# A change to a kernel

A Trainium2 kernel in Tile for eight cores. Each change is traced through the code before it is run; then its result is given, and at the end why.

## The inputs

From the reference program:

~~~python
kernel_name = 'mk_seq_postln_d1_jaxref_r4_73cf97'
~~~

The reference program's inputs, by name, type and shape, before any split over the cores:

~~~text
L0_attn_hidden_states: bfloat16 [2, 1024, 512]
L0_attn_Wq: bfloat16 [512, 2048]
L0_attn_Wk: bfloat16 [512, 2048]
L0_attn_Wv: bfloat16 [512, 2048]
L0_attn_Wo: bfloat16 [2048, 512]
L0_ffn_w_router: bfloat16 [512]
L0_ffn_wq: bfloat16 [512, 2048]
L0_ffn_bq: bfloat16 [2048]
L0_ffn_wk: bfloat16 [512, 1024]
L0_ffn_bk: bfloat16 [1024]
L0_ffn_wv: bfloat16 [512, 1024]
L0_ffn_bv: bfloat16 [1024]
L0_ffn_wo: bfloat16 [2048, 512]
L0_ffn_w_gate: bfloat16 [512, 2048]
L0_ffn_w_up: bfloat16 [512, 2048]
L0_ffn_w_down: bfloat16 [2048, 512]
L0_ffn_ln1_w: bfloat16 [512]
L0_ffn_ln2_w: bfloat16 [512]
~~~

## The kernel

This version passes the check below.

~~~python
import numpy as np
import concourse.bass as bass
from concourse import mybir
BF = mybir.dt.bfloat16
F16 = mybir.dt.float16
F32 = mybir.dt.float32
U32 = mybir.dt.uint32
ACT = mybir.ActivationFunctionType
ALU = mybir.AluOpType
AX = mybir.AxisListType
ALL = ("core_a", "core_b", "hbm")
def input_shard_spec():
    return {
        "L0_attn_Wq": (None, ALL),
        "L0_attn_Wk": (None, ALL),
        "L0_attn_Wv": (None, ALL),
        "L0_ffn_wq": (None, ALL),
        "L0_ffn_bq": (ALL,),
        "L0_ffn_wk": (None, ALL),
        "L0_ffn_bk": (ALL,),
        "L0_ffn_wv": (None, ALL),
        "L0_ffn_bv": (ALL,),
    }
def _tables():
    pos = np.arange(1024, dtype=np.float32)
    inv = (1.0 / 10000.0 ** (np.arange(0, 128, 2, dtype=np.float32) / np.float32(128))).astype(np.float32)
    ang = (pos[:, None] * inv[None, :]).astype(np.float32)
    cs = np.concatenate([np.cos(ang)] * 2 + [np.sin(ang)] * 2, axis=1).reshape(8, 128, 256)
    tok = (np.arange(8)[:, None, None] * 128 + np.arange(128)[None, :, None] + np.array([0, 1024])[None, None, :])
    r, q = np.arange(8)[:, None], np.arange(8)[None, :]
    thr = np.where(q < r, 1e-37, np.where(q == r, -3e38, 0.0)).astype(np.float32)
    thr = np.broadcast_to(thr[:, None, :], (8, 128, 8)).copy()
    own = np.where(np.arange(128)[:, None] < np.arange(128)[None, :], 1e-37, 0.0)
    return cs.astype(np.float16), tok.astype(np.float16), thr, own
def kernel(tc, ins, outs):
    import ml_dtypes
    nc = tc.nc
    out = outs[0]
    x = ins["L0_attn_hidden_states"]
    G8 = [list(range(8))]
    SC = 128.0 ** -0.5
    cs_np, tok_np, thr_np, own_np = _tables()
    cs_d = nc.inline_tensor(cs_np, name="cs_table")
    tok_d = nc.inline_tensor(tok_np, name="tok_table")
    thr_d = nc.inline_tensor(thr_np, name="thr_table")
    thro_d = nc.inline_tensor(own_np.astype(ml_dtypes.bfloat16), name="own_table")
    eye = np.eye(128, dtype=np.float32)
    eyeb_d = nc.inline_tensor(eye.astype(ml_dtypes.bfloat16), name="eye_bf")
    eyeh_d = nc.inline_tensor(eye.astype(np.float16), name="eye_h")
    eyef_d = nc.inline_tensor(eye, name="eye_f")
    iota_d = nc.inline_tensor(np.broadcast_to(np.arange(128, dtype=np.float16), (128, 128)).copy(), name="iota_f")
    corner = np.zeros((128, 384), np.float32)
    corner[64:, 0:64] = -1e30
    corner[:64, 320:384] = -1e30
    corner_d = nc.inline_tensor(corner.astype(ml_dtypes.bfloat16), name="corner")
    neg_d = nc.inline_tensor((eye * -1e30).astype(ml_dtypes.bfloat16), name="neg_eye")
    selm = np.zeros((128, 2, 128), np.float16)
    selm[0, 0, :] = 1.0
    selm[1:3, 1, :] = 1.0
    selm_d = nc.inline_tensor(selm, name="selm")
    nc.scalar.preload_act_table_set("natural_log_exp_and_others")
    with tc.sbuf_pool(name="w", bufs=1) as wp, tc.psum_pool(name="ps", bufs=2) as pp:
        pid = nc.sync.partition_id()
        def load(shape, dt, name, src, eng=None):
            t = wp.tile(shape, dt, name=name)
            (eng or nc.sync).dma_start(out=t[:], in_=src)
            return t
        idle = wp.tile([128, 512], BF, name="idle", tag="to0")
        nc.vector.memset(idle[:], 0.0)
        xx = wp.tile([128, 8192], BF, name="xx", tag="big")
        x0 = xx[:, 0:4096].rearrange("p (t d) -> p t d", d=512)
        xT0 = xx[:, 4096:8192].rearrange("p (k t) -> p k t", t=1024)
        x0v = x[0, :, :].rearrange("(t p) d -> p t d", p=128)
        nc.sync.dma_start(out=x0[:, 0:2, :], in_=x0v[:, 0:2, :])
        eyeb = load([128, 128], BF, "eyeb", eyeb_d[:, :])
        wqkv = [wp.tile([128, 4, 256], BF, name=f"w{nm}_sb") for nm in "qkv"]
        def loadw(i, eng):
            nm = ("L0_attn_Wq", "L0_attn_Wk", "L0_attn_Wv")[i]
            eng.dma_start(out=wqkv[i][:], in_=ins[nm].rearrange("(k p) n -> p k n", p=128))
        nc.sync.dma_start(out=x0[:, 2:4, :], in_=x0v[:, 2:4, :])
        loadw(0, nc.sync)
        loadw(1, nc.sync)
        nc.sync.dma_start(out=x0[:, 4:6, :], in_=x0v[:, 4:6, :])
        nc.sync.dma_start(out=x0[:, 6:8, :], in_=x0v[:, 6:8, :])
        loadw(2, nc.sync)
        cornerb = load([128, 384], BF, "cornerb", corner_d[:, :])
        nege = load([128, 128], BF, "nege", neg_d[:, :])
        eyeh = load([128, 128], F16, "eyeh", eyeh_d[:, :])
        xr = load([128, 2, 512], BF, "xr", x[:, bass.ds(pid * 128, 128), :].rearrange("b p d -> p b d"))
        cst = load([128, 256], F16, "cst", cs_d[bass.ds(pid, 1), :, :].rearrange("a p d -> (a p) d"))
        tok = load([128, 2], F16, "tok", tok_d[bass.ds(pid, 1), :, :].rearrange("a p d -> (a p) d"))
        wo_sb = wp.tile([128, 16, 512], BF, name="wo_sb")
        thr = load([128, 8], F32, "thr", thr_d[bass.ds(pid, 1), :, :].rearrange("a p r -> (a p) r"))
        thro = load([128, 128], BF, "thro", thro_d[:, :])
        eyef = load([128, 128], F32, "eyef", eyef_d[:, :])
        iota = load([128, 128], F16, "iota", iota_d[:, :])
        selt = load([128, 2, 128], F16, "selt", selm_d[:, :, :])
        wr = load([128, 512], BF, "wr", ins["L0_ffn_w_router"][:].partition_broadcast(128))
        ln_bf = wp.tile([128, 2, 4], BF, name="ln_bf")
        nc.sync.dma_start(out=ln_bf[:, 0, :], in_=ins["L0_ffn_ln1_w"].rearrange("(k p) -> p k", p=128))
        nc.sync.dma_start(out=ln_bf[:, 1, :], in_=ins["L0_ffn_ln2_w"].rearrange("(k p) -> p k", p=128))
        fin_w = wp.tile([128, 4, 512], BF, name="fin_w", tag="t4")
        nc.sync.dma_start(out=fin_w[:, :, 0:256], in_=ins["L0_ffn_wq"].rearrange("(k p) n -> p k n", p=128))
        nc.sync.dma_start(out=fin_w[:, :, 256:384], in_=ins["L0_ffn_wk"].rearrange("(k p) n -> p k n", p=128))
        nc.sync.dma_start(out=fin_w[:, :, 384:512], in_=ins["L0_ffn_wv"].rearrange("(k p) n -> p k n", p=128))
        bias_r = wp.tile([1, 384], BF, name="bias_r")
        nc.sync.dma_start(out=bias_r[:, 0:256], in_=ins["L0_ffn_bq"][:].unsqueeze(0))
        nc.sync.dma_start(out=bias_r[:, 256:384], in_=ins["L0_ffn_bk"][:].unsqueeze(0))
        bv_bf = wp.tile([128, 1], BF, name="bv_bf")
        nc.sync.dma_start(out=bv_bf[:], in_=ins["L0_ffn_bv"].rearrange("(h p) -> p h", p=128))
        fwo_sb = wp.tile([128, 16, 512], BF, name="fwo_sb")
        wg_sb = wp.tile([128, 4, 2048], BF, name="wg_sb")
        wd_sb = wp.tile([128, 16, 512], BF, name="wd_sb")
        def pieces(dst, nm, pat):
            src = ins[nm].rearrange(pat, p=128)
            n = dst.shape[1] // 4
            return [(dst[:, n * i : n * (i + 1), :], src[:, n * i : n * (i + 1), :]) for i in range(4)]
        bulk = pieces(wo_sb, "L0_attn_Wo", "(h p) n -> p h n") + pieces(fwo_sb, "L0_ffn_wo", "(h p) n -> p h n")
        bulk += pieces(wg_sb, "L0_ffn_w_gate", "(k p) n -> p k n") + pieces(wd_sb, "L0_ffn_w_down", "(h p) n -> p h n")
        def wait_for(d, inst):
            tc.add_manual_dep(
                d.ins,
                inst.ins.name,
                mybir.DependencyInfo(mybir.DependencyClass.Sync, mybir.DependencyReason.DATA),
                reason="bulk transfers leave the queues free for the exchanges",
            )
        def load_after(inst, n):
            for _ in range(n):
                dst, src = bulk.pop(0)
                wait_for(nc.sync.dma_start(out=dst, in_=src), inst)
        def behind(inst, prev):
            if prev is not None:
                tc.add_manual_dep(
                    inst.ins,
                    prev.ins.name,
                    mybir.DependencyInfo(mybir.DependencyClass.NoSync, mybir.DependencyReason.DATA),
                    reason="issue order",
                )
        ones_f = wp.tile([128, 128], F32, name="ones_f")
        nc.gpsimd.memset(ones_f[:], 1.0)
        ones_h = wp.tile([128, 1], F16, name="ones_h")
        nc.gpsimd.memset(ones_h[:], 1.0)
        mean_h = wp.tile([128, 128], F16, name="mean_h")
        nc.gpsimd.memset(mean_h[:], 1.0 / 512.0)
        eps5 = wp.tile([128, 1], F32, name="eps5")
        nc.gpsimd.memset(eps5[:], 1e-5)
        epsq = wp.tile([128, 1], F32, name="epsq")
        nc.gpsimd.memset(epsq[:], 0.25e-5)
        eps6 = wp.tile([128, 1], F32, name="eps6")
        nc.gpsimd.memset(eps6[:], 1e-6)
        ext = wp.tile([128, 2, 128], F16, name="ext")
        nc.gpsimd.memset(ext[:], 0.0)
        nc.gpsimd.tensor_copy(ext[:, :, 0], tok[:])
        ln_f = wp.tile([128, 2, 4], F32, name="ln_f")
        nc.gpsimd.tensor_copy(ln_f[:], ln_bf[:])
        bv_f = wp.tile([128, 1], F32, name="bv_f")
        nc.gpsimd.tensor_copy(bv_f[:], bv_bf[:])
        w7 = wp.tile([128, 4, 640], F16, name="w7")
        lnq = wp.tile([128, 4], F32, name="lnq")
        nc.gpsimd.tensor_scalar_mul(lnq[:], ln_f[:, 0, :], SC)
        for k in range(4):
            nc.gpsimd.tensor_scalar_mul(w7[:, k, 0:256], fin_w[:, k, 0:256], lnq[:, k : k + 1])
            nc.gpsimd.tensor_scalar_mul(w7[:, k, 256:384], fin_w[:, k, 256:384], ln_f[:, 0, k : k + 1])
            nc.gpsimd.tensor_scalar_mul(w7[:, k, 512:640], fin_w[:, k, 384:512], ln_f[:, 0, k : k + 1])
        nc.gpsimd.tensor_scalar_mul(w7[:, :, 384:448], w7[:, :, 320:384], -1.0)
        nc.gpsimd.tensor_copy(w7[:, :, 448:512], w7[:, :, 256:320])
        brow = wp.tile([128, 512], F16, name="brow")
        nc.gpsimd.memset(brow[:], 0.0)
        nc.gpsimd.tensor_scalar_mul(brow[0:1, 0:256], bias_r[:, 0:256], SC)
        nc.gpsimd.tensor_copy(brow[0:1, 256:384], bias_r[:, 256:384])
        nc.gpsimd.tensor_scalar_mul(brow[0:1, 384:448], brow[0:1, 320:384], -1.0)
        nc.gpsimd.tensor_copy(brow[0:1, 448:512], brow[0:1, 256:320])
        wsum = wp.tile([128, 1], F32, name="wsum")
        minus = wp.tile([128, 1], F16, name="minus")
        nc.gpsimd.tensor_scalar_mul(minus[:], eyeh[:, 0:1], -1.0)
        xT1 = wp.tile([128, 8, 4, 128], BF, name="xT1")
        rh = [[wp.tile([128, 8, 128], F16, name=f"rh{b}{h}") for h in range(2)] for b in range(2)]
        sall = [wp.tile([128, 8, 1], F32, name=f"sall{b}") for b in range(2)]
        rx = [wp.tile([128, 8, 64], F16, name=f"rx{b}") for b in range(2)]
        rxe = [wp.tile([128, 8, 48], F16, name=f"rxe{b}") for b in range(2)]
        hall = [wp.tile([128, 8, 64], F16, name=f"hall{b}") for b in range(2)]
        call = [wp.tile([128, 8, 96], F16, name=f"call{b}") for b in range(2)]
        ra = wp.tile([128, 8, 2, 2, 16], F16, name="ra")
        tall = [wp.tile([128, 8, 512], BF, name=f"tall{b}") for b in range(2)]
        fin_all = wp.tile([128, 2, 512], BF, name="fin_all")
        idx_all = wp.tile([128, 2], F32, name="idx_all")
        def ps(tag, shape, dt=F32):
            return pp.tile(shape, dt, name=f"ps_{tag}", tag=tag)
        shared = [xT1[:], fin_all[:], idx_all[:], ra[:]]
        for b in range(2):
            shared += [rh[b][0][:], rh[b][1][:], sall[b][:], rx[b][:], rxe[b][:], hall[b][:], call[b][:], tall[b][:]]
        with tc.collective(replica_groups=G8, shared_outs=shared, sems=20) as cc:
            sems = list(cc.sems)
            order = tc.manual_schedule(engines={mybir.EngineType.PE, mybir.EngineType.DVE, mybir.EngineType.Activation})
            order.__enter__()
            def exchange(dst, src, **kw):
                s = sems.pop()
                n = cc.remote_dma_broadcast_einops(dst, src, remote_sem=s, **kw)
                sent = cc.last_trigger
                cc.wait_inc(s, n, acquire=[dst])
                return sent
            def allgather(dst, src, pat="R p f -> S p R f", **kw):
                return exchange(dst, src, repeat=pat, **kw)
            def alltoall(dst, src):
                return exchange(dst, src, rearrange="R p S f -> S p R f")
            def xpose(t):
                pt = ps("A" if t % 2 else "B", [128, 4, 128], BF)
                for k in range(4):
                    nc.tensor.transpose(pt[:, k, :], x0[:, t, k * 128 : (k + 1) * 128], eyeb[:])
                if t % 2:
                    nc.scalar.activation(xT0[:, :, t * 128 : (t + 1) * 128], pt[:], ACT.Copy)
                else:
                    nc.vector.tensor_copy(xT0[:, :, t * 128 : (t + 1) * 128], pt[:])
            QT = [[wp.tile([128, 1024], F16, name=f"QT{b}{h}", tag=f"QT{h}") for h in range(2)] for b in range(2)]
            KT = [[wp.tile([128, 1024], F16, name=f"KT{b}{h}", tag=f"KT{h}") for h in range(2)] for b in range(2)]
            V = [wp.tile([128, 8, 256], F16, name=f"V{b}") for b in range(2)]
            def xcols(b, k, t0, t1):
                if b == 0:
                    return xT0[:, k, t0 * 128 : t1 * 128]
                return xT1[:, t0:t1, k, :] if t1 - t0 > 1 else xT1[:, t0, k, :]
            def proj(dst, w_sb, b, h, scale, c, gate=None):
                pq = ps("A", [128, 512])
                for k in range(4):
                    m = nc.tensor.matmul(pq[:], w_sb[:, k, h * 128 : (h + 1) * 128], xcols(b, k, 4 * c, 4 * c + 4), start=(k == 0), stop=(k == 3))
                    if k == 0:
                        behind(m, gate)
                nc.scalar.activation(dst[:, c * 512 : (c + 1) * 512], pq[:], ACT.Copy, scale=scale)
            def projV(b, t2, gate=None):
                pv = ps("A", [128, 2, 256])
                for u in range(2):
                    for k in range(4):
                        t = 2 * t2 + u
                        m = nc.tensor.matmul(pv[:, u, :], xcols(b, k, t, t + 1), wqkv[2][:, k, :], start=(k == 0), stop=(k == 3))
                        if u == 0 and k == 0:
                            behind(m, gate)
                nc.scalar.activation(V[b][:, 2 * t2 : 2 * t2 + 2, :], pv[:], ACT.Copy)
            def warm(n, tag="A", cols=512, src=None):
                w = ps(tag, [128, 512])
                src = wo_sb[:, 0, :] if src is None else src
                for _ in range(n):
                    nc.tensor.matmul(w[:, 0:cols], src[:, 0:128], src[:, 0:cols], start=True, stop=True)
            class Pair:
                pass
            def scores(b, h, i0):
                o = Pair()
                o.b, o.h, o.i0, o.rng, o.p, o.sm = b, h, i0, [], [], []
                banks = []
                for i in (i0, i0 + 1):
                    lo, hi = max(0, i - 1), min(7, i + 1)
                    n = hi - lo + 1
                    off = lo - (i - 1)
                    o.rng.append((i, lo, n, off))
                    s = ps("S", [128, 384])
                    banks.append(s)
                    a, e = off * 128, (off + n) * 128
                    nc.tensor.matmul(s[:, a:e], QT[b][h][:, i * 128 : (i + 1) * 128], KT[b][h][:, lo * 128 : (hi + 1) * 128], start=True, stop=True)
                for (i, lo, n, off), s in zip(o.rng, banks):
                    a, e = off * 128, (off + n) * 128
                    nmx = wp.tile([128, 1], F32, name="nmx", bufs=4)
                    sn = wp.tile([128, 384], F32, name="sn", bufs=3)
                    nc.vector.tensor_tensor_reduce(sn[:, a:e], s[:, a:e], cornerb[:, a:e], -1.0, 3e38, ALU.add, ALU.min, nmx[:])
                    p = wp.tile([128, 384], F16, name="p", bufs=4)
                    sm = wp.tile([128, 1], F32, name="sm", bufs=4)
                    nc.scalar.activation(p[:, a:e], sn[:, a:e], ACT.Exp, bias=nmx[:], scale=-1.0, accum_out=sm[:])
                    o.p.append(p)
                    o.sm.append(sm)
                return o
            def normalise(o):
                for (i, lo, n, off), p, sm in zip(o.rng, o.p, o.sm):
                    a, e = off * 128, (off + n) * 128
                    rs = wp.tile([128, 1], F32, name="rs", bufs=4)
                    nc.vector.reciprocal(rs[:], sm[:])
                    nc.vector.tensor_scalar_mul(p[:, a:e], p[:, a:e], rs[:])
            def transposes(o):
                o.tp = ps("T", [128, 2, 384], F16)
                for (i, lo, n, off), p in zip(o.rng, o.p):
                    for c in range(n):
                        c0 = (off + c) * 128
                        o.last = nc.tensor.transpose(o.tp[:, i - o.i0, c0 : c0 + 128], p[:, c0 : c0 + 128], eyeh[:])
            def probs(o, eng):
                o.pT = wp.tile([128, 768], F16, name="pT", bufs=3)
                a = o.rng[0][3] * 128
                e = 384 + (o.rng[1][3] + o.rng[1][2]) * 128
                tpf = o.tp[:].rearrange("p u f -> p (u f)")
                if eng == "both":
                    nc.vector.tensor_copy(o.pT[:, a:384], tpf[:, a:384])
                    nc.scalar.activation(o.pT[:, 384:e], tpf[:, 384:e], ACT.Copy)
                elif eng == "dve":
                    nc.vector.tensor_copy(o.pT[:, a:e], tpf[:, a:e])
                else:
                    nc.scalar.activation(o.pT[:, a:e], tpf[:, a:e], ACT.Copy)
            def values(o, av):
                for i, lo, n, off in o.rng:
                    for c in range(n):
                        c0 = (i - o.i0) * 384 + (off + c) * 128
                        nc.tensor.matmul(av[:, (i % 4) * 128 : (i % 4 + 1) * 128], V[o.b][:, lo + c, o.h * 128 : (o.h + 1) * 128], o.pT[:, c0 : c0 + 128], start=(c == 0), stop=(c == n - 1))
            def Q(b, h, c):
                return lambda: proj(QT[b][h], wqkv[0], b, h, SC, c)
            def K(b, h, c):
                return lambda: proj(KT[b][h], wqkv[1], b, h, 1.0, c)
            def Vp(b, t2):
                return lambda: projV(b, t2)
            z = [wp.tile([128, 512], F16, name=f"z{b}") for b in range(2)]
            cr = [wp.tile([128, 1], F32, name=f"cr{b}") for b in range(2)]
            sc = [wp.tile([128, 1], F32, name=f"sc{b}") for b in range(2)]
            xsT = wp.tile([128, 4, 2, 16], F32, name="xsT")
            hown = wp.tile([128, 2, 64], F16, name="hown")
            cow = wp.tile([128, 2, 6, 16], F16, name="cow")
            qx = [wp.tile([128, 2, 2, 128], F16, name=f"qx{b}") for b in range(2)]
            kx = [wp.tile([128, 2, 2, 128], F16, name=f"kx{b}") for b in range(2)]
            ga = wp.tile([128, 8, 2, 2, 16], F16, name="ga")
            fv = [wp.tile([128, 128], F16, name=f"fv{b}") for b in range(2)]
            Y = [None, None]
            def wo_part(b, h, g0=0, g1=8):
                if h == 0 and g0 == 0:
                    Y[b] = ps("A", [128, 512])
                    nc.tensor.matmul(Y[b][:], eyeb[:], xr[:, b, :], start=True, stop=False)
                for g in range(g0, g1):
                    m = nc.tensor.matmul(Y[b][:], rh[b][h][:, g, :], wo_sb[:, 2 * g + h, :], start=False, stop=(h == 1 and g == 7))
                return m
            lnst = {}
            def score_stats(b):
                y = Y[b]
                st = wp.tile([128, 6], F32, name="st")
                mv = wp.tile([128, 2], F32, name="mv", bufs=2)
                nc.vector.bn_stats(st[:], y[:])
                nc.vector.bn_aggr(mv[:], st[:])
                rstd = wp.tile([128, 1], F32, name="rstd", bufs=2)
                nc.scalar.activation(rstd[:], mv[:, 1:2], ACT.Ln, bias=eps5[:])
                nc.scalar.activation(rstd[:], rstd[:], ACT.Exp, scale=-0.5)
                lnst[b] = mv, rstd
            def score_send(b):
                y, (mv, rstd) = Y[b], lnst[b]
                yw = wp.tile([128, 1], F32, name="yw")
                junk = wp.tile([128, 512], BF, name="junk", tag="sn", bufs=3)
                nc.vector.scalar_tensor_tensor(junk[:], y[:], 1.0, wr[:], ALU.mult, ALU.mult, accum_out=yw[:])
                t0 = wp.tile([128, 1], F32, name="t0")
                nc.vector.tensor_scalar(t0[:], mv[:, 0:1], wsum[:], yw[:], ALU.mult, ALU.subtract)
                nc.vector.scalar_tensor_tensor(sc[b][:], t0[:], -1.0, rstd[:], ALU.mult, ALU.mult)
                allgather(sall[b][:], sc[b][:])
            def score_rows(b):
                y, (mv, rstd) = Y[b], lnst[b]
                nmr = wp.tile([128, 1], F32, name="nmr")
                nc.vector.scalar_tensor_tensor(nmr[:], mv[:, 0:1], -1.0, rstd[:], ALU.mult, ALU.mult)
                nc.scalar.activation(z[b][:], y[:], ACT.Identity, bias=nmr[:], scale=rstd[:])
                nc.vector.tensor_copy(ext[:, b, 1:2], sc[b][:])
                nc.vector.tensor_sub(ext[:, b, 2:3], sc[b][:], ext[:, b, 1:2])
                nc.vector.tensor_scalar(cr[b][:], mv[:, 1:2], rstd[:], rstd[:], ALU.mult, ALU.mult)
                nc.scalar.activation(cr[b][:], cr[b][:], ACT.Ln, bias=epsq[:])
                nc.scalar.activation(cr[b][:], cr[b][:], ACT.Exp, scale=-0.5)
            tos = {}
            def make_rows(b):
                tos[b] = wp.tile([128, 512], BF, name="to", tag=f"to{b}")
                nc.scalar.activation(tos[b][:], z[b][:], ACT.Copy, scale=cr[b][:])
            def spread_rows(b):
                return allgather(tall[b][:], tos[b][:])
            def store_rows(b, inst):
                d = nc.sync.dma_start(out=out[b, :, :].rearrange("(r p) f -> p r f", p=128), in_=tall[b][:])
                wait_for(d, inst)
            srs = [wp.tile([128, 128], F32, name=f"srs{b}", tag="srs") for b in range(2)]
            gms = {}
            POOL_R = (6, 7)
            dgs = {}
            def own_diag(b):
                dgs[b] = wp.tile([128, 128], F32, name="dg", tag="sn", bufs=3)
                nc.vector.tensor_scalar_mul(dgs[b][:], eyef[:], sc[b][:])
            def own_row(b):
                srow = ps("B", [128, 128])
                nc.tensor.matmul(srow[:], ones_f[:], dgs[b][:], start=True, stop=True)
                nc.scalar.activation(srs[b][:], srow[:], ACT.Copy)
            def compare(b):
                gms[b] = wp.tile([128, 9, 128], F16, name="gm", tag="t4") if b == 0 else gms[0]
                gm = gms[b]
                nc.vector.scalar_tensor_tensor(gm[:, 8, :], srs[b][:], sc[b][:], thro[:], ALU.subtract, ALU.is_lt)
                for r in range(8):
                    eng = nc.gpsimd if r in POOL_R else nc.vector
                    gms["last"] = eng.tensor_scalar(gm[:, r, :], srs[b][:], sall[b][:, r, :], thr[:, r : r + 1], ALU.subtract, ALU.is_lt)
            sel = wp.tile([128, 128], F16, name="sel")
            def rank(b):
                rk = ps("B", [128, 1])
                for n, r in enumerate((8, 0, 1, 2, 3, 4, 5, 6, 7)):
                    nc.tensor.matmul(rk[:], gms[b][:, r, :], ones_h[:], start=(n == 0), stop=(n == 8))
                nc.vector.tensor_scalar(sel[:], iota[:], rk[:], None, ALU.is_equal)
            gxt = {}
            def gather_x(b):
                gxt[b] = gx_t = wp.tile([128, 896], F16, name="gx", tag=f"KT{b}")
                gx = gx_t[:, 0:512].rearrange("p (s k c) -> p s k c", s=8, k=4)
                for u in range(2):
                    g = ps("T", [128, 2, 128])
                    for k in (0, 1):
                        nc.tensor.matmul(g[:, k, :], z[b][:, (2 * u + k) * 128 : (2 * u + k + 1) * 128], sel[:], start=True, stop=True)
                    gv = g[:].rearrange("p k (s c) -> p s k c", c=16)
                    if u == 0 or b == 0:
                        nc.scalar.activation(gx[:, :, 2 * u : 2 * u + 2, :], gv, ACT.Copy)
                    else:
                        nc.vector.tensor_copy(gx[:, :, 2:4, :], gv)
                return alltoall(rx[b][:], gx.rearrange("p s k c -> p s (k c)"))
            def gather_e(b):
                ge = gxt[b][:, 512:896].rearrange("p (s k c) -> p s k c", s=8, k=3)
                g = ps("T", [128, 3, 128])
                for k, lhs in enumerate((ext[:, b, :], cst[:, 0:128], cst[:, 128:256])):
                    nc.tensor.matmul(g[:, k, :], lhs, sel[:], start=True, stop=True)
                gv = g[:].rearrange("p k (s c) -> p s k c", c=16)
                if b == 0:
                    nc.scalar.activation(ge, gv, ACT.Copy)
                else:
                    nc.vector.tensor_copy(ge, gv)
                alltoall(rxe[b][:], ge.rearrange("p s k c -> p s (k c)"))
            sqs = {}
            def own_slots(b):
                xs = ps("A", [128, 64])
                for r in range(8):
                    nc.tensor.matmul(xs[:], eyeh[:], rx[b][:, r, :], start=(r == 0), stop=(r == 7))
                nc.scalar.activation(hown[:, b, :], xs[:], ACT.Copy)
                allgather(hall[b][:], hown[:, b, :])
                sqs[b] = wp.tile([128, 64], F16, name="sqo")
                nc.scalar.activation(sqs[b][:], xs[:], ACT.Square)
            def own_rows(b):
                ms = ps("T", [128, 16])
                for k in range(4):
                    nc.tensor.matmul(ms[:], mean_h[:], sqs[b][:, k * 16 : (k + 1) * 16], start=(k == 0), stop=(k == 3))
                lnm = wp.tile([128, 16], F32, name="lnm")
                nc.scalar.activation(lnm[:], ms[:], ACT.Ln, bias=eps6[:])
                xe = ps("T", [128, 48])
                for r in range(8):
                    nc.tensor.matmul(xe[:], eyeh[:], rxe[b][:, r, :], start=(r == 0), stop=(r == 7))
                co = cow[:, b]
                rro = wp.tile([128, 16], F32, name="rro")
                nc.vector.tensor_copy(co[:, 5, :], xe[:, 0:16])
                nc.scalar.activation(rro[:], lnm[:], ACT.Exp, scale=-0.5)
                nc.scalar.activation(co[:, 3, :], lnm[:], ACT.Exp, scale=0.5)
                nc.scalar.activation(co[:, 4, :], lnm[:], ACT.Exp, scale=-0.5)
                nc.vector.tensor_mul(co[:, 0:2, :], xe[:, 16:48].rearrange("p (j c) -> p j c", c=16), rro[:].unsqueeze(1).broadcast_to([128, 2, 16]))
                nc.vector.scalar_tensor_tensor(co[:, 2, :], xe[:, 16:32], -1.0, rro[:], ALU.mult, ALU.mult)
                allgather(call[b][:], co.rearrange("p j c -> p (j c)"))
            mk = [wp.tile([128, 128], BF, name=f"mk{b}") for b in range(2)]
            class Qkv:
                def __init__(self, b):
                    self.b, self.H, self.C = b, hall[b], call[b]
                    self.nk = 128 * (b + 1)
                    self.res, self.rs, self.pT = {}, {}, {}
                def project(self, i0, i1):
                    if i0 == 0:
                        self.pq = ps("A" if self.b else "S", [128, 4, 128])
                    for i in range(i0, i1):
                        for k in range(4):
                            nc.tensor.matmul(self.pq[:, i, :], w7[:, k, i * 128 : (i + 1) * 128], self.H[:, :, k * 16 : (k + 1) * 16], start=(i == 0 and k == 0), stop=False)
                def start(self):
                    self.hT = wp.tile([128, 4, 128], F16, name="hT", bufs=2)
                    self.eT = wp.tile([128, 2, 128], F16, name="eT", bufs=2)
                    nc.scalar.activation(self.hT[:].rearrange("p k (r c) -> p k r c", c=16), self.H[:].rearrange("p r (k c) -> p k r c", c=16), ACT.Copy)
                def tokens(self, prev):
                    behind(nc.gpsimd.tensor_copy(self.eT[:].rearrange("p j (r c) -> p j r c", c=16), self.C[:, :, 64:96].rearrange("p r (j c) -> p j r c", c=16)), prev)
                def keys(self):
                    b = self.b
                    nc.tensor.matmul(pkey[:, b * 128 : (b + 1) * 128], selt[:, 0, :], self.eT[:, 1, :], start=True, stop=True)
                    nc.tensor.matmul(pkey[:, 256 + 2 * b : 257 + 2 * b], self.eT[:, 1, :], minus[:], start=True, stop=True)
                    nc.tensor.matmul(pkey[:, 257 + 2 * b : 258 + 2 * b], self.eT[:, 0, :], eyeh[:, 0:1], start=True, stop=True)
                def mask(self):
                    b = self.b
                    nc.scalar.activation(mk[b][:], pkey[:, b * 128 : (b + 1) * 128], ACT.Relu, bias=col[:, 2 * b : 2 * b + 1])
                def bias(self):
                    for i in range(4):
                        nc.tensor.matmul(self.pq[:, i, :], brow[:, i * 128 : (i + 1) * 128], self.C[:, :, 48:64], start=False, stop=(i == 3))
                def vals(self):
                    for k in range(4):
                        nc.tensor.matmul(pv[:, self.b, :], self.hT[:, k, :], w7[:, k, 512:640], start=(k == 0), stop=(k == 3))
                def vals_out(self):
                    nc.scalar.activation(fv[self.b][:], pv[:, self.b, :], ACT.Copy, scale=col[:, 2 * self.b + 1 : 2 * self.b + 2])
                def rope(self):
                    b = self.b
                    pk = self.pq[:, 2:4, :].rearrange("p i (r c) -> p i r c", c=16)
                    for j in range(2):
                        cs = self.C[:, :, j * 16 : (j + 2) * 16].rearrange("p r (j c) -> p j r c", c=16)
                        nc.vector.tensor_mul(kx[b][:, j].rearrange("p i (r c) -> p i r c", c=16), pk, cs)
                    cs = self.C[:, :, 0:32].rearrange("p r (j c) -> p j r c", c=16)
                    for h in range(2):
                        q = self.pq[:, h, :].rearrange("p (r c) -> p r c", c=16).unsqueeze(1).broadcast_to([128, 2, 8, 16])
                        nc.vector.tensor_mul(qx[b][:, h].rearrange("p j (r c) -> p j r c", c=16), q, cs)
                def score(self, h):
                    b, nk = self.b, self.nk
                    s = ps("A" if b else "S", [128, 256])
                    o = b * 128
                    for j in range(2):
                        for u in range(2):
                            nc.tensor.matmul(s[:, o : o + 128], qx[b][:, h, j, :], kx[b][:, j, u, :], start=(j == 0 and u == 0), stop=False)
                    if b == 1:
                        for j in range(2):
                            for u in range(2):
                                nc.tensor.matmul(s[:, 0:128], qx[b][:, h, j, :], kx[0][:, j, u, :], start=False, stop=False)
                    nc.tensor.matmul(s[:, o : o + 128], nege[:], mk[b][:], start=False, stop=True)
                    nmx = wp.tile([128, 1], F32, name="fnmx", bufs=4)
                    nc.vector.tensor_reduce(nmx[:], s[:, 0:nk], axis=AX.X, op=ALU.max, negate=True)
                    p = wp.tile([128, 256], F16, name="fp", bufs=4)
                    sm = wp.tile([128, 1], F32, name="fsm", bufs=4)
                    nc.scalar.activation(p[:, 0:nk], s[:, 0:nk], ACT.Exp, bias=nmx[:], accum_out=sm[:])
                    self.res[h] = (p, sm)
                def inverse(self, h):
                    self.rs[h] = wp.tile([128, 1], F32, name="frs", bufs=4)
                    nc.vector.reciprocal(self.rs[h][:], self.res[h][1][:])
                def norm(self, h):
                    p, sm = self.res[h]
                    nc.vector.tensor_scalar_mul(p[:, 0 : self.nk], p[:, 0 : self.nk], self.rs[h][:])
                def turn(self, h0, h1, eng):
                    b, nk = self.b, self.nk
                    tp = ps("T", [128, (h1 - h0) * nk], F16)
                    self.pT[h0] = wp.tile([128, 256], F16, name="fpT", bufs=4)
                    for c in range(b + 1):
                        for h in range(h0, h1):
                            o = (c * (h1 - h0) + h - h0) * 128
                            nc.tensor.transpose(tp[:, o : o + 128], self.res[h][0][:, c * 128 : (c + 1) * 128], eyeh[:])
                    if eng == "act":
                        nc.scalar.activation(self.pT[h0][:], tp[:], ACT.Copy)
                    else:
                        nc.vector.tensor_copy(self.pT[h0][:], tp[:])
                def av(self, h0, h1, tag, eng):
                    b, n = self.b, (h1 - h0) * 128
                    av = ps(tag, [128, n])
                    for c in range(b + 1):
                        nc.tensor.matmul(av[:], fv[c][:], self.pT[h0][:, c * n : (c + 1) * n], start=(c == 0), stop=(c == b))
                    gv = ga[:, :, b, h0:h1, :]
                    avv = av[:].rearrange("p (h s c) -> p s h c", s=8, c=16)
                    if eng == "act":
                        nc.scalar.activation(gv, avv, ACT.Identity, bias=bv_f[:])
                    else:
                        nc.vector.tensor_scalar_add(gv, avv, bv_f[:])
            slots = [(b, h, i0) for b in range(2) for h in range(2) for i0 in (0, 2, 4, 6)]
            warm(11, "S", 256, idle[:])
            for t in range(4):
                xpose(t)
            warm(3, "S", 256, idle[:])
            Q(0, 0, 0)()
            K(0, 0, 0)()
            for t in range(4, 8):
                xpose(t)
            o = {0: scores(*slots[0])}
            Q(0, 0, 1)()
            K(0, 0, 1)()
            normalise(o[0])
            pt = ps("T", [128, 4, 128], BF)
            for k in range(4):
                nc.tensor.transpose(pt[:, k, :], xr[:, 1, k * 128 : (k + 1) * 128], eyeb[:])
            xT1o = wp.tile([128, 512], BF, name="xT1o", tag="to0")
            ev = nc.vector.tensor_copy(xT1o[:], pt[:].rearrange("p k t -> p (k t)"))
            allgather(xT1[:].rearrange("p r k t -> p r (k t)"), xT1o[:])
            load_after(ev, 2)
            fill = [
                [Vp(0, 0), Vp(0, 1)],
                [Vp(0, 2), Q(0, 1, 0)],
                [K(0, 1, 0), Vp(0, 3)],
                [K(0, 1, 1), Q(0, 1, 1)],
                [Q(1, 0, 0)],
                [K(1, 0, 0)],
                [K(1, 0, 1), Vp(1, 0)],
                [Vp(1, 1), Q(1, 0, 1)],
                [Q(1, 1, 0)],
                [Vp(1, 2), K(1, 1, 0)],
                [Vp(1, 3), K(1, 1, 1)],
                [Q(1, 1, 1)],
                [lambda: wo_part(0, 0, 0, 4)],
                [lambda: wo_part(0, 0, 4, 8)],
                [lambda: wo_part(1, 0, 0, 4)],
                [lambda: wo_part(1, 0, 4, 8)],
            ]
            nload = [2, 2, 2, 1, 1, 2, 2, 1, 0, 2, 2, 1, 0, 0, 0, 0]
            state = {}
            def finish_values(m):
                b, h, i0 = slots[m]
                if i0 == 0:
                    state["aT"] = wp.tile([128, 8, 128], F16, name="aT", bufs=2)
                if i0 % 4 == 0:
                    state["av"] = ps("B", [128, 512])
                values(o[m], state["av"])
            def evac_values(m):
                b, h, i0 = slots[m]
                if i0 % 4 == 2:
                    q4 = (i0 // 4) * 4
                    avv = state["av"][:].rearrange("p (a f) -> p a f", f=128)
                    if m >= 9:
                        nc.vector.tensor_copy(state["aT"][:, q4 : q4 + 2, :], avv[:, 0:2, :])
                        nc.scalar.activation(state["aT"][:, q4 + 2 : q4 + 4, :], avv[:, 2:4, :], ACT.Copy)
                    else:
                        nc.vector.tensor_copy(state["aT"][:, q4 : q4 + 4, :], avv)
                if i0 == 6:
                    alltoall(rh[b][h][:], state["aT"][:])
            for n in range(16):
                if n < 15:
                    o[n + 1] = scores(*slots[n + 1])
                fs = fill[n]
                fs[0]()
                if n > 0:
                    finish_values(n - 1)
                transposes(o[n])
                if n > 0:
                    evac_values(n - 1)
                probs(o[n], "both" if n >= 10 else "dve" if n % 2 else "act")
                if n < 15:
                    normalise(o[n + 1])
                if n == 4:
                    wu_t = wp.tile([128, 8192], BF, name="wu_t", tag="big")
                    wu_sb = wu_t[:].rearrange("p (k n) -> p k n", k=4)
                    bulk.extend(pieces(wu_sb, "L0_ffn_w_up", "(k p) n -> p k n"))
                if n == 6:
                    nc.vector.reduce_sum(wsum[:], wr[:], axis=AX.X)
                for fn in fs[1:]:
                    fn()
                if n == 15:
                    finish_values(15)
                    evac_values(15)
                load_after(o[n].last, nload[n])
            assert not bulk
            wo_part(0, 1)
            score_stats(0)
            wo_part(1, 1)
            score_send(0)
            own_diag(0)
            score_stats(1)
            score_rows(0)
            score_send(1)
            own_diag(1)
            own_row(0)
            compare(0)
            rank(0)
            warm(8, "S")
            own_row(1)
            score_rows(1)
            compare(1)
            behind(gather_x(0), gms["last"])
            warm(6, "S")
            gather_e(0)
            rank(1)
            make_rows(0)
            warm(2, "S")
            gather_x(1)
            gather_e(1)
            own_slots(0)
            make_rows(1)
            warm(3, "S")
            own_rows(0)
            warm(2, "S", 256)
            q0 = Qkv(0)
            q1 = Qkv(1)
            own_slots(1)
            q0.start()
            q0.project(0, 1)
            own_rows(1)
            q0.project(1, 4)
            q0.bias()
            q1.start()
            q1.project(0, 4)
            q1.bias()
            q0.rope()
            sent = spread_rows(0)
            sent = spread_rows(1)
            q0.tokens(sent)
            q1.tokens(sent)
            for b in range(2):
                behind(nc.gpsimd.tensor_copy(xsT[:, :, b, :], hown[:, b, :].rearrange("p (k c) -> p k c", c=16)), sent)
            pkey = ps("T", [128, 260])
            col = wp.tile([128, 4], F32, name="col")
            q0.keys()
            q1.keys()
            nc.scalar.activation(col[:], pkey[:, 256:260], ACT.Copy)
            q0.mask()
            q1.mask()
            pv = ps("B", [128, 2, 128])
            q0.vals()
            q1.vals()
            q0.vals_out()
            q1.vals_out()
            q1.rope()
            q0.score(0)
            q0.score(1)
            q1.score(0)
            q0.inverse(0)
            q1.score(1)
            q0.norm(0)
            q0.inverse(1)
            q1.inverse(0)
            q0.norm(1)
            q1.norm(0)
            q1.inverse(1)
            q0.turn(0, 2, "dve")
            q1.norm(1)
            q1.turn(0, 1, "act")
            q0.av(0, 2, "B", "act")
            q1.turn(1, 2, "dve")
            q1.av(0, 1, "B", "act")
            q1.av(1, 2, "S", "dve")
            alltoall(ra[:].rearrange("p r b h c -> p r (b h c)"), ga[:].rearrange("p s b h c -> p s (b h c)"))
            ix = ps("T", [16, 2])
            for b in range(2):
                nc.tensor.matmul(ix[:, b : b + 1], cow[:, b, 5, :], eyeh[:, 0:1], start=True, stop=True)
            ixs = wp.tile([16, 2], F32, name="ixs")
            nc.scalar.activation(ixs[:], ix[:], ACT.Copy)
            allgather(idx_all[:], ixs[:], "R p f -> S (R p) f")
            gs = ps("T", [128, 2, 16])
            nc.tensor.matmul(gs[:], selt[:, 1, :], cow[:, :, 5, :], start=True, stop=True)
            gt = wp.tile([128, 32], F32, name="gt")
            nc.scalar.activation(gt[:], gs[:].rearrange("p b c -> p (b c)"), ACT.Exp, scale=-1.0)
            warm(6, "S", 256)
            nc.vector.tensor_scalar_add(gt[:], gt[:], 1.0)
            nc.vector.reciprocal(gt[:], gt[:])
            idx_u = wp.tile([128, 2], U32, name="idx_u")
            nc.vector.tensor_copy(idx_u[:], idx_all[:])
            xsf = xsT[:].rearrange("p k b c -> p k (b c)")
            xo = ps("B", [128, 4, 2, 16])
            nc.tensor.matmul(xo[:], eyeh[:], hown[:].rearrange("p b (k c) -> p k b c", c=16), start=True, stop=False)
            for k in range(4):
                for hh in range(16):
                    m = nc.tensor.matmul(xo[:, k], fwo_sb[:, hh, k * 128 : (k + 1) * 128], ra[:, hh // 2, :, hh % 2, :], start=False, stop=(k == 3 and hh == 15))
            for b in range(2):
                store_rows(b, m)
            warm(2, "S", 256)
            xof = xo[:].rearrange("p k b c -> p k (b c)")
            h2 = wp.tile([128, 4, 32], F16, name="h2")
            nc.vector.tensor_mul(h2[:], xof, ln_f[:, 1, :].unsqueeze(2).broadcast_to([128, 4, 32]))
            sq2 = wp.tile([128, 4, 32], F16, name="sq2")
            nc.scalar.activation(sq2[:], xof, ACT.Square)
            hm = wp.tile([128, 16, 32], F16, name="hm")
            pgu, sg = {}, {}
            def gate_up(q, c0=0, c1=8):
                if c0 == 0:
                    pgu[q] = ps("A" if q % 2 else "S", [128, 8, 32])
                for c in range(c0, c1):
                    w = wg_sb if c < 4 else wu_sb
                    col = (4 * q + c % 4) * 128
                    for k in range(4):
                        nc.tensor.matmul(pgu[q][:, c, :], w[:, k, col : col + 128], h2[:, k, :], start=(k == 0), stop=(k == 3))
            def silu(q):
                gu = wp.tile([128, 4, 32], F32, name="gu", bufs=2)
                nc.vector.tensor_mul(gu[:], pgu[q][:, 0:4, :], rr2[:].unsqueeze(1).broadcast_to([128, 4, 32]))
                sg[q] = wp.tile([128, 4, 32], F32, name="sg", bufs=2)
                nc.scalar.activation(sg[q][:], gu[:], ACT.Silu)
            def product(q):
                nc.vector.tensor_mul(hm[:, 4 * q : 4 * q + 4, :], sg[q][:], pgu[q][:, 4:8, :])
            for q in range(4):
                if q == 0:
                    gate_up(0, 0, 3)
                    ms2 = ps("T", [128, 32])
                    for k in range(4):
                        nc.tensor.matmul(ms2[:], mean_h[:], sq2[:, k, :], start=(k == 0), stop=(k == 3))
                    rr2 = wp.tile([128, 32], F32, name="rr2")
                    nc.scalar.activation(rr2[:], ms2[:], ACT.Ln, bias=eps6[:])
                    nc.scalar.activation(rr2[:], rr2[:], ACT.Exp, scale=-0.5)
                    nc.scalar.preload_act_table_set("silu_and_others")
                    xd = wp.tile([128, 4, 32], F32, name="xd")
                    nc.vector.tensor_sub(xd[:], xof, xsf)
                    nc.vector.tensor_mul(xd[:], xd[:], gt[:].unsqueeze(1).broadcast_to([128, 4, 32]))
                    xg = wp.tile([128, 4, 32], F16, name="xg")
                    nc.vector.scalar_tensor_tensor(xg[:], xsf, 2.0, xd[:], ALU.mult, ALU.add)
                    gate_up(0, 3, 8)
                else:
                    gate_up(q)
                silu(q)
                if q > 0:
                    product(q - 1)
            product(3)
            nc.scalar.preload_act_table_set("natural_log_exp_and_others")
            dn = [ps("B", [128, 2, 32]) for _ in range(2)]
            for q in range(4):
                for k in range(4):
                    for c in range(4 * q, 4 * q + 4):
                        nc.tensor.matmul(dn[k // 2][:, k % 2, :], wd_sb[:, c, k * 128 : (k + 1) * 128], hm[:, c, :], start=(c == 0 and k % 2 == 0), stop=(c == 15 and k % 2 == 1))
            gr = wp.tile([128, 32], F32, name="gr")
            nc.vector.tensor_mul(gr[:], gt[:], rr2[:])
            fp = [ps("T", [32, 2, 128]) for _ in range(2)]
            for k in range(4):
                nc.tensor.matmul(fp[k // 2][:, k % 2, :], xg[:, k, :], eyeh[:], start=(k % 2 == 0), stop=False)
            fT = wp.tile([128, 4, 32], F16, name="fT", tag="sel")
            for u in range(2):
                nc.vector.tensor_mul(fT[:, 2 * u : 2 * u + 2, :], dn[u][:], gr[:].unsqueeze(1).broadcast_to([128, 2, 32]))
                for k in range(2 * u, 2 * u + 2):
                    nc.tensor.matmul(fp[u][:, k % 2, :], fT[:, k, :], eyeh[:], start=False, stop=(k % 2 == 1))
            fst = wp.tile([32, 2, 6], F32, name="fst")
            fmv = wp.tile([32, 2], F32, name="fmv")
            for u in range(2):
                nc.vector.bn_stats(fst[:, u, :], fp[u][:].rearrange("p k f -> p (k f)"))
            nc.vector.bn_aggr(fmv[:], fst[:])
            frs = wp.tile([32, 1], F32, name="frstd")
            nc.scalar.activation(frs[:], fmv[:, 1:2], ACT.Ln, bias=eps5[0:32, :])
            nc.scalar.activation(frs[:], frs[:], ACT.Exp, scale=-0.5)
            fob = wp.tile([32, 512], BF, name="fob")
            fnm = wp.tile([32, 1], F32, name="fnm")
            nc.vector.scalar_tensor_tensor(fnm[:], fmv[:, 0:1], -1.0, frs[:], ALU.mult, ALU.mult)
            nc.scalar.activation(fob[:, 256:512], fp[1][:].rearrange("p k f -> p (k f)"), ACT.Identity, bias=fnm[:], scale=frs[:])
            nc.vector.tensor_scalar(fob[:, 0:256], fp[0][:].rearrange("p k f -> p (k f)"), fmv[:, 0:1], frs[:], ALU.subtract, ALU.mult)
            allgather(fin_all[:], fob[:], "R (b p) f -> S (R p) b f", sizes={"b": 2, "p": 16})
            of = out[:, :, :].rearrange("b t f -> (b t) f")
            puts = [
                nc.gpsimd.indirect_dma_start(out=of, out_offset=bass.IndirectOffsetOnAxis(ap=idx_u[:, b : b + 1], axis=0), in_=fin_all[:, b, :], in_offset=None)
                for b in range(2)
            ]
            order.__exit__(None, None, None)
            tc.declare_no_dep(puts[1].ins, puts[0].ins, reason="the row numbers of the two batches are disjoint")
~~~

## The check

Each version is built for the chip and then run in the instruction-level simulator with its race detector on. The run must end, and the outputs must be finite and agree with the reference within bounds. A version can fail by a data race, a semaphore race, a deadlock, NaN or inf, wrong values, a read of memory that it has not written, or a refusal by the build. The simulator fills memory that was never written with NaN and refuses most reads of bytes that still belong to an earlier tile. Tile gives a tile its slot at its first write; tiles of one tag take their slots in the order in which the code first writes them, while other ready work may be reordered; a deadlock over slots is found when the kernel is built.

## Change 1, to the kernel above

~~~diff
--- before.py
+++ after.py
@@ -337,16 +337,16 @@
                 t0 = wp.tile([128, 1], F32, name="t0")
                 nc.vector.tensor_scalar(t0[:], mv[:, 0:1], wsum[:], yw[:], ALU.mult, ALU.subtract)
                 nc.vector.scalar_tensor_tensor(sc[b][:], t0[:], -1.0, rstd[:], ALU.mult, ALU.mult)
-                allgather(sall[b][:], sc[b][:])
+                return allgather(sall[b][:], sc[b][:])
             def score_rows(b):
                 y, (mv, rstd) = Y[b], lnst[b]
-                nmr = wp.tile([128, 1], F32, name="nmr")
+                nmr = wp.tile([128, 1], F32, name="nmr", bufs=2)
                 nc.vector.scalar_tensor_tensor(nmr[:], mv[:, 0:1], -1.0, rstd[:], ALU.mult, ALU.mult)
                 nc.scalar.activation(z[b][:], y[:], ACT.Identity, bias=nmr[:], scale=rstd[:])
-                nc.vector.tensor_copy(ext[:, b, 1:2], sc[b][:])
-                nc.vector.tensor_sub(ext[:, b, 2:3], sc[b][:], ext[:, b, 1:2])
-                nc.vector.tensor_scalar(cr[b][:], mv[:, 1:2], rstd[:], rstd[:], ALU.mult, ALU.mult)
-                nc.scalar.activation(cr[b][:], cr[b][:], ACT.Ln, bias=epsq[:])
+                nc.scalar.activation(ext[:, b, 1:2], sc[b][:], ACT.Copy)
+                nc.scalar.activation(ext[:, b, 2:3], ext[:, b, 1:2], ACT.Identity, bias=sc[b][:], scale=-1.0)
+                nc.scalar.activation(cr[b][:], mv[:, 1:2], ACT.Copy, scale=rstd[:])
+                nc.scalar.activation(cr[b][:], cr[b][:], ACT.Ln, bias=epsq[:], scale=rstd[:])
                 nc.scalar.activation(cr[b][:], cr[b][:], ACT.Exp, scale=-0.5)
             tos = {}
             def make_rows(b):
@@ -357,29 +357,30 @@
             def store_rows(b, inst):
                 d = nc.sync.dma_start(out=out[b, :, :].rearrange("(r p) f -> p r f", p=128), in_=tall[b][:])
                 wait_for(d, inst)
-            srs = [wp.tile([128, 128], F32, name=f"srs{b}", tag="srs") for b in range(2)]
-            gms = {}
-            POOL_R = (6, 7)
+            srs = {}
             dgs = {}
             def own_diag(b):
                 dgs[b] = wp.tile([128, 128], F32, name="dg", tag="sn", bufs=3)
-                nc.vector.tensor_scalar_mul(dgs[b][:], eyef[:], sc[b][:])
+                nc.scalar.activation(dgs[b][:], eyef[:], ACT.Copy, scale=sc[b][:])
             def own_row(b):
                 srow = ps("B", [128, 128])
                 nc.tensor.matmul(srow[:], ones_f[:], dgs[b][:], start=True, stop=True)
                 nc.scalar.activation(srs[b][:], srow[:], ACT.Copy)
-            def compare(b):
-                gms[b] = wp.tile([128, 9, 128], F16, name="gm", tag="t4") if b == 0 else gms[0]
-                gm = gms[b]
-                nc.vector.scalar_tensor_tensor(gm[:, 8, :], srs[b][:], sc[b][:], thro[:], ALU.subtract, ALU.is_lt)
-                for r in range(8):
-                    eng = nc.gpsimd if r in POOL_R else nc.vector
-                    gms["last"] = eng.tensor_scalar(gm[:, r, :], srs[b][:], sall[b][:, r, :], thr[:, r : r + 1], ALU.subtract, ALU.is_lt)
+            gm = {}
+            def compare_start(b):
+                srs[b] = wp.tile([128, 128], F32, name=f"srs{b}")
+                gm[b] = wp.tile([128, 9, 128], F16, name=f"gm{b}", tag=("t4", "QT0")[b])
+            def compare_own(b):
+                nc.vector.scalar_tensor_tensor(gm[b][:, 8, :], srs[b][:], sc[b][:], thro[:], ALU.subtract, ALU.is_lt)
+            def compare(b, eng, rs):
+                for r in rs:
+                    m = eng.tensor_scalar(gm[b][:, r, :], srs[b][:], sall[b][:, r, :], thr[:, r : r + 1], ALU.subtract, ALU.is_lt)
+                return m
             sel = wp.tile([128, 128], F16, name="sel")
             def rank(b):
                 rk = ps("B", [128, 1])
                 for n, r in enumerate((8, 0, 1, 2, 3, 4, 5, 6, 7)):
-                    nc.tensor.matmul(rk[:], gms[b][:, r, :], ones_h[:], start=(n == 0), stop=(n == 8))
+                    nc.tensor.matmul(rk[:], gm[b][:, r, :], ones_h[:], start=(n == 0), stop=(n == 8))
                 nc.vector.tensor_scalar(sel[:], iota[:], rk[:], None, ALU.is_equal)
             gxt = {}
             def gather_x(b):
@@ -614,19 +615,28 @@
             wo_part(1, 1)
             score_send(0)
             own_diag(0)
+            compare_start(0)
+            own_row(0)
+            first = compare(0, nc.gpsimd, (4,))
+            warm(3, "S")
             score_stats(1)
+            compare_own(0)
+            sent = score_send(1)
+            compare_start(1)
+            behind(sent, first)
+            own_diag(1)
+            behind(compare(0, nc.gpsimd, (5,)), sent)
+            compare(0, nc.gpsimd, (6, 7))
+            own_row(1)
+            last = compare(1, nc.gpsimd, (7,))
             score_rows(0)
-            score_send(1)
-            own_diag(1)
-            own_row(0)
-            compare(0)
+            warm(4, "S")
+            compare(0, nc.vector, (0, 1, 2, 3))
+            compare_own(1)
+            score_rows(1)
             rank(0)
-            warm(8, "S")
-            own_row(1)
-            score_rows(1)
-            compare(1)
-            behind(gather_x(0), gms["last"])
-            warm(6, "S")
+            compare(1, nc.vector, (0, 1, 2, 3, 4, 5, 6))
+            behind(gather_x(0), last)
             gather_e(0)
             rank(1)
             make_rows(0)
~~~

### Trace

1. The diff, in order.
 - `score_send` returns the trigger of the `sall[b]` exchange.
 - `nmr` gets `bufs=2`. Four small DVE operations on `ext[:, b, 1:3]` and `cr[b]` become ACT operations.
 - `srs` becomes a dict with one tile per batch instead of one shared tag. `own_diag` moves from DVE to ACT.
 - `gms` becomes `gm`. `gm0` keeps tag `t4` and `gm1` takes tag `QT0`. `compare` splits into `compare_start`, `compare_own` and `compare(b, eng, rs)`.
 - The tail is reordered, with Pool comparing rows 4 to 7 of batch 0 and row 7 of batch 1. Three `behind` edges are new or renamed, and the warm calls differ.

2. ACT operands. `ACT.Copy, scale=sc[b][:]` has the form of an ACTIVATE with a `[128,1]` pointer scale. The Trainium skill's page on ScalarE gives `func(scale * in + bias)` with pointer operands and fp32 arithmetic.
 - `ext[:, b, 2:3]` becomes `-ext1 + sc`, equal to the former `sc - ext1`.
 - `cr` becomes `var*rstd`, then `Ln(rstd*(var*rstd) + epsq)`, the former expression. Its in-place use has step 1 and equal shapes.
 - Everything here lies in SBUF, so no narrow PSUM write arises.

3. Is the ranking still exact? `own_diag` gives `eyef*sc`, which is sc on the diagonal and zero elsewhere, with no rounding since the factor is 1. The `ones_f` matmul then has the same inputs as before, and `srs` the same values. The thresholds are unchanged. Batch 0 covers 8, {4}, {5}, {6,7}, {0..3}. Batch 1 covers 8, {7}, {0..6}. Nine planes are written for each, and `rank` reads exactly those nine, so no plane is read unwritten.

4. Names. `compare_start(0)` runs before `own_row(0)` and `compare_start(1)` before `own_row(1)`, so `srs[b]` and `gm[b]` exist at each use. `own_diag(b)` sets `dgs[b]` before `own_row(b)`. No `gms` remains: the line `behind(gather_x(0), gms["last"])` is replaced by one using `last`, assigned from `compare(1, nc.gpsimd, (7,))`. `compare` returns `m`, which `rs` never leaves unset. `sent` is reassigned later, after its uses here.

5. SBUF space. Growth is 512 (a second `srs`) + 256 (`QT0` from 2048 to 2304) + 32 (`nmr`) = 800 bytes. The total needs adding up.
 - Large weights and inputs: big 16384, to0/to1 2048, wqkv 6144, xr 2048, wo/fwo/wg/wd 65536, t4 4096, w7 5120, wr 1024, brow 1024, bias_r 768: 104192.
 - Constants: eyeb, nege, eyeh 768, cornerb 768, cst 512, thro 256, eyef 512, iota 256, selt 512, ones_f 512, mean_h 256, ext 512: 4864, making 109056.
 - Shared buffers: xT1 8192, rh 8192, rx 2048, rxe 1536, hall 2048, call 3072, ra 1024, tall 16384, fin_all 2048: 44544, making 153600.
 - QT/KT 8192, V 8192, sn 4608, p 3072, pT 4608, z 2048, xsT 512, hown 256, cow 384, qx 2048, kx 2048, ga 1024, fv 512, srs 512, sel 256, sqo 128: 38400, making 192000.
 - mk 512, hT 2048, eT 1024, fp 2048, fpT 2048, aT 4096, gt 128, h2 and sq2 512, hm 1024, gu and sg 2048, xd 512, xg 256, fob 1024, gr 128: 17408, making 209408.
 - Small tiles padded to 32 bytes, with lnm, rro, fst and rr2: about 2176, making 211584.
 The new total is about 212384 against about 212,800. It fits by about 400 bytes.

6. Slots. `gm1` is the third tile of `QT0`, after QT00 and QT10. QT10's last readers are the matmuls of `scores` in slots 8 to 11, all traced before the tail and ahead of `own_row(1)` on PE, and `gm1` needs `srs[1]` from that row. `gm0` follows `fin_w`, whose readers are the early Pool multiplies into `w7`. Does a first write on Pool instead of DVE close a cycle? `compare(0, nc.gpsimd, (4,))` needs `srs0` and `sall0`, neither of which needs `gm0`. Tag `sn` has three slots and the order junk0, dg0, junk1, dg1; dg1 reuses a slot whose readers are earlier. `nmr`, `mv` and `rstd` each have two slots for two batches.

7. PSUM. Tags A, B, S and T hold two banks each. Y0 and Y1 fill A until `score_rows(0)` and `score_rows(1)`; the next A tiles are in `own_slots`, later on every engine. Tag B runs srow0, srow1, rk0, rk1: rk0 needs the ACT copy of srow0 and rk1 that of srow1, both issued earlier. `warm(3, "S")` and `warm(4, "S")` read the loaded `wo_sb` and their results go unread.

8. Does the fixed order of PE, DVE and ACT hold a cycle?
 - ACT: stats0, dg0, copy srs0, stats1, dg1, copy srs1, rows0, rows1, then the `gather_x(0)` copies.
 - DVE: stats0, send0, stats1, own0, send1, nmr0, compare0 rows 0 to 3, own1, nmr1, sel0, compare1 rows 0 to 6, sel1.
 - PE: Y0, Y1, srow0, srow1, rk0, gather_x(0), gather_e(0), rk1.
 own0 needs srs0, which ACT copies before stats1. send1 needs ACT stats1, fed by DVE bn ahead of own0. dg1 needs sc1 from send1; srow1 needs dg1; own1 needs srs1. rows1 needs nmr1, after own1, and ACT has copied srs1 already. rk0 needs DVE planes 8 and 0 to 3 plus Pool planes, all ahead of sel0. sel1 overwrites `sel` after gather_e(0), which precedes rk1 on PE. No edge points backward.

9. Pool and the cores. `behind(sent, first)` holds the `sall1` trigger until plane 4 of batch 0, which waits for `sall0` from all cores. Could cores wait on one another for ever? Each sends `sall0` with no dependence on any received score, so all eight arrive, plane 4 runs, and all send `sall1`. Then `compare(0, nc.gpsimd, (5,))` follows `sent`, and `last` needs `sall1` and `srs1`. The `gather_x(0)` trigger follows `last`. The chain sall0, plane 4, sall1, last, rx0 is acyclic. Planes 5 to 7 of batch 0 feed rk0 and wait on nothing after it, so any Pool reordering is harmless.

10. Races. Pool and DVE write disjoint planes of `gm`, and `rank` depends on both writers through Tile. `srs0` and `srs1` are now separate, so Pool reading `srs0` late cannot meet `own_row(1)` writing `srs1`. Each exchange still pops its own semaphore: 1+4+2+2+2+2+2+2+1+1+1 = 20, matching `sems=20`. Pool reads only SBUF: `srs`, `sall`, `thr`.

11. Weighing. No fault was found. The riskiest new access is Pool's first write of `gm1` into the former `QT10` bytes, closed by `own_row(1)` following the last `scores` on PE. Next come the trigger held by `behind(sent, first)`, closed because `sall0` depends on no received score, and the narrow space margin of step 5. The forecast is a pass.

Verdict before the run: it passes the check (chance of passing: 86 in 100).

### Result

The version passed the check.

## Why change 1 passed

A near version read memory that it had not written, or went out of bounds:

~~~text
concourse.bass_interp.WorkerFailure: Worker process crashed during simulation: 1 (exit code 1), 2 (exit code 1), 3 (exit code 1), 5 (exit code 1), 6 (exit code 1), 7 (exit code 1), 8 (exit code 1)
Worker 1 raised RuntimeError: Attempt to read data for sbuf tensor srs1_255 (id: 93) accessed memory that's potentially conflicting with
- srs0_254 (line 360, id: 92)
(The other workers' errors are in this exception's `raised`, and on stderr.)
~~~

From that version to this one:

~~~diff
--- before.py
+++ after.py
@@ -358,5 +358,5 @@
                 d = nc.sync.dma_start(out=out[b, :, :].rearrange("(r p) f -> p r f", p=128), in_=tall[b][:])
                 wait_for(d, inst)
-            srs = [wp.tile([128, 128], F32, name=f"srs{b}", tag="srs") for b in range(2)]
+            srs = {}
             dgs = {}
             def own_diag(b):
@@ -367,5 +367,8 @@
                 nc.tensor.matmul(srow[:], ones_f[:], dgs[b][:], start=True, stop=True)
                 nc.scalar.activation(srs[b][:], srow[:], ACT.Copy)
-            gm = [wp.tile([128, 9, 128], F16, name=f"gm{b}", tag=("t4", "aT")[b], bufs=b + 1) for b in range(2)]
+            gm = {}
+            def compare_start(b):
+                srs[b] = wp.tile([128, 128], F32, name=f"srs{b}")
+                gm[b] = wp.tile([128, 9, 128], F16, name=f"gm{b}", tag=("t4", "QT0")[b])
             def compare_own(b):
                 nc.vector.scalar_tensor_tensor(gm[b][:, 8, :], srs[b][:], sc[b][:], thro[:], ALU.subtract, ALU.is_lt)
@@ -613,4 +616,5 @@
             score_send(0)
             own_diag(0)
+            compare_start(0)
             own_row(0)
             first = compare(0, nc.gpsimd, (4,))
@@ -619,10 +623,11 @@
             compare_own(0)
             sent = score_send(1)
+            compare_start(1)
             behind(sent, first)
             own_diag(1)
             behind(compare(0, nc.gpsimd, (5,)), sent)
             compare(0, nc.gpsimd, (6, 7))
+            own_row(1)
             last = compare(1, nc.gpsimd, (7,))
-            own_row(1)
             score_rows(0)
             warm(4, "S")
~~~

The riskiest place is Pool's read of `srs[1]` in `last = compare(1, nc.gpsimd, (7,))`. Those bytes are written only by `nc.scalar.activation(srs[b][:], srow[:], ACT.Copy)` inside `own_row(1)`. The passing version traces `own_row(1)` directly before that compare, so Tile records the write first and makes Pool wait for it.

The near version had the two lines the other way round, and gave both `srs` tiles the one-slot tag `"srs"`. Pool's read of `srs1` then had no earlier write to depend on, while the slot still belonged to `srs0`. The message names this pair: a read of `srs1_255` conflicting with `srs0_254`.

The deciding rule comes from the code and the message: Tile by itself orders a read after a write only if the write is traced first, and the simulator refuses most reads of bytes that still belong to another tile. Separate slots without the reordering would likely have left Pool reading unwritten bytes (not run).

In the kernel before the change the same shared tag was safe, because `own_row(1)` stood before `compare(1)`. The new version also gives each batch its own `srs` slot through `compare_start`, so early work on batch 1 need not wait for `srs0` to be released.

On a chip. No chip run of this version is shown, and a pass in the simulator leaves that open.

The trace in hindsight. One count in step 1 is false: three DVE operations, not four, move to ACT, since the `Ln` on `cr[b]` was already an ACT operation; nothing later rests on it. Steps 6 and 8 decided it: `gm1` "needs `srs[1]` from that row", and the ACT copy of srs1 comes early. Step 4 closes only that the names exist, and never states that `own_row(1)` writes `srs[1]` before Pool's row 7 reads it, which is the near version's fault; step 11 names the `gm1` slot instead as riskiest. Recounted, step 5's 212384 bytes leave about 400 of about 212,800, and step 10's twenty exchanges match `sems=20`. The pass settles the doubts about space, the held `sall1` trigger and slot cycles for the checker.

To carry over. When a comparison is moved to another engine and issued earlier, check for each tile it reads that the writing line is traced before it, and that the tile does not share a one-slot tag with one still in use.
